# A change to a kernel

A Trainium2 kernel in raw Bass. Each change is traced through the code before it is run; then its result is given, and at the end why.

## The inputs

From the reference program:

~~~python
kernel_name = 'mk_seq_postln_d1_jaxref_r4_af8b33'
~~~

The reference program's inputs, by name, type and shape:

~~~text
L0_attn_x: float32 [8, 1024, 256]
L0_attn_Wq1: float32 [256, 256]
L0_attn_Wq2: float32 [256, 256]
L0_attn_Wk1: float32 [256, 256]
L0_attn_Wk2: float32 [256, 256]
L0_attn_Wv: float32 [512, 256]
L0_attn_Wc: float32 [256, 512]
L0_attn_gn_w: float32 [32]
L0_attn_gn_b: float32 [32]
L0_attn_gamma: float32 [32]
L0_attn_lq1: float32 [16, 1, 1]
L0_attn_lk1: float32 [16, 1, 1]
L0_attn_lq2: float32 [16, 1, 1]
L0_attn_lk2: float32 [16, 1, 1]
L0_ffn_wqkv: float32 [2, 256, 1536]
L0_ffn_q_scale: float32 [2, 64]
L0_ffn_k_scale: float32 [2, 64]
L0_ffn_wo: float32 [2, 512, 256]
L0_ffn_ln_g: float32 [2, 256]
L0_ffn_ln_b: float32 [2, 256]
L0_ffn_w1: float32 [2, 256, 1364]
L0_ffn_b1: float32 [2, 1364]
L0_ffn_w2: float32 [2, 682, 256]
L0_ffn_b2: float32 [2, 256]
~~~

## The kernel

This version passes the check below. Parts that the changes do not touch are left out, as marked.

~~~python
import math
from contextlib import ExitStack
import concourse.bass as bass
from concourse import mybir
F32 = mybir.dt.float32
BF16 = mybir.dt.bfloat16
ALU = mybir.AluOpType
ACT = mybir.ActivationFunctionType
AX_X = mybir.AxisListType.X
P = 128
EPS = 1e-5
NEG = -3.0e38
START = 64
HEADS = 16
# ... lines 15 to 24 left out
LHEADS = 8
LD = 64
WIN = 8
HID = 682
HB = 6
HP = -(-HID // HB)
NORM_SHIFT = 10
def done(n):
    return n + START
def sent(n):
    return 16 * n + START
# ... lines 36 to 44 left out
    for half in range(2):
# ... lines 46 to 50 left out
SLOTS = 2 * len(PIECES) + 1
BESIDE = (4, 4, 3, 3, 3, 2, 2, 3)
T_AT = 6
AHEAD = 2 * SLOTS - 1
def slot_of(k):
    return k + (k >= T_AT)
# ... lines 57 to 62 stand in the diff
        def sb(name, shape, dt):
            n = 2 if dt == BF16 else 4
            for x in shape[1:]:
                n *= x
            at = (top[0] + 31) // 32 * 32
            top[0] = at + n
            return nc.alloc_sbuf_tensor_at(name, shape, dt, offset=at)
        def sem(name):
            s = ctx.enter_context(nc.semaphore(name))
            counters.append(s)
            return s
        counters = []
        ps = ctx.enter_context(nc.psum_tensor("ps", [P, 8, 512], F32))
# ... lines 76 to 81 left out
        identf = sb("identf", [P, P], F32)
# ... lines 83 to 118 left out
        window = sb("window", [P, 2, 256], F32)
# ... lines 120 to 123 left out
        tabc = sb("tabc", [P, WIN, 4, LD], F32)
        tab = sb("tab", [P, WIN, 4, LD], F32)
        scl = sb("scl", [P, 4, LD], F32)
        lnp = sb("lnp", [P, 2, 2], F32)
        b1 = sb("b1", [HP, 2, HB], F32)
# ... lines 129 to 140 stand in the diff
        sm = sb("sm", [P, 2, 2, 256], F32)
        mxw = sb("mxw", [P, 4, 2], F32)
        sumw = sb("sumw", [P, 4, 2], F32)
        ptw = sb("ptw", [P, 2, 4, P], F32)
        ot = sb("ot", [P, 4, 1024], F32)
# ... lines 146 to 201 left out
        k2_ready = sem("k2_ready")
        tab_done = sem("tab_done")
        xin_ready = sem("xin_ready")
        xs_ready = sem("xs_ready")
        xw_ready = sem("xw_ready")
        qk_full = sem("qk_full")
        v_full = sem("v_full")
        vt_done = sem("vt_done")
        sqw_done = sem("sqw_done")
        ssq_done = sem("ssq_done")
# ... lines 212 to 217 stand in the diff
        rot_done = sem("rot_done")
        tq_full = sem("tq_full")
        tq_read = sem("tq_read")
        s_full = sem("s_full")
# ... lines 222 to 225 left out
        t_full = sem("t_full")
        t_read = sem("t_read")
        o_full = sem("o_full")
        o_read = sem("o_read")
        wo_full = sem("wo_full")
        xm_done = sem("xm_done")
# ... lines 232 to 251 left out
        pool_passed = sem("pool_passed")
# ... lines 253 to 256 left out
        def _(sp):
# ... lines 258 to 263 left out
            with sp.Fori(0, nb) as b:
# ... lines 265 to 274 left out
                def max_rows(h):
                    slot = SLOTS - 1 if h == 0 else AHEAD + (h - 1) * SLOTS + (T_AT if h < HEADS - 1 else 0)
# ... lines 277 to 304 left out
            with sp.Fori(0, LAYERS) as l:
# ... lines 306 to 313 left out
                def load(b):
                    lb = l * nb + b
                    sp.wait_ge(xs_ready, done(lb))
                    sp.dma_start(xin[:], d["sx"][bass.ds(lb, 1)].rearrange("a c p t -> p (a c) t")).then_inc(xin_ready, 16)
                def store(b):
                    lb = l * nb + b
# ... lines 320 to 339 left out
        def _(pe):
# ... lines 341 to 343 left out
            def feature_norm(k, src, ready):
                for half in range(2):
                    ready(half)
                    for c in range(2):
                        mmi = pe.matmul(ps[:, 4 + half, :], mean_w[:], src[:, c, half * 512:half * 512 + 512],
                                        start=c == 0, stop=c == 1)
                    mmi.then_inc(mean_full, 1)
                for half in range(2):
                    pe.wait_ge(sq_done, done(k * 2 + half + 1))
                    for c in range(2):
                        mmi = pe.matmul(ps[:, 6 + half, :], mean_w[:], sq[:, c, :], start=c == 0, stop=c == 1)
                    mmi.then_inc(var_full, 1)
            with pe.Fori(0, nb) as b:
# ... lines 357 to 359 left out
                for s in range(QKV_SLOTS):
# ... lines 361 to 367 left out
                    for kc in range(2):
                        if 8 <= s < 16:
                            blk = s - 8
                            mmi = pe.matmul(ps[:, s % 4, :], xt[:, kc, blk * P:(blk + 1) * P], wv[:, kc, :],
                                            start=kc == 0, stop=kc == 1)
                        else:
                            c, n, half = k // 8, k % 8 // 2, k % 2
                            mmi = pe.matmul(ps[:, s % 4, :], wqk[:, kc, n, c, :], xt[:, kc, half * 512:half * 512 + 512],
# ... lines 376 to 390 left out
                def scores(g, u, kb, i):
                    if kb == 0 and i == 0:
                        pe.wait_ge(mrow_ready, sent(2 * g + 2))
                    pe.wait_ge(exp_done, done(g * 16 + 2 * kb + i - 1))
                    for half, lo, hi in halves(kb):
                        mmi = pe.matmul(ps[:, 2 * i + half, lo - half * 512:hi - half * 512],
                                        kt[0:KALL, u, i, kb * P:(kb + 1) * P], qt[0:KALL, u, i, lo:hi],
                                        start=True, stop=True)
                    mmi.then_inc(st_full, 1)
                def values(g, u, kb, n):
                    half, lo, hi = halves(kb)[n]
                    if kb == 0:
                        pe.wait_ge(ev_done, done(g * 2 + (half - 1)))
                    if n == 0:
                        if kb == 0:
                            pe.wait_ge(vs_ready, done(g + 1))
                        pe.wait_ge(masked, done(g * 8 + kb + 1))
                    for q in range(4):
                        i = q % 2
                        w = vs[:, u % 2, kb, i, :] if q < 2 else ones[:]
                        mmi = pe.matmul(ps[32 * q:32 * q + 32, 4 + half, lo - half * 512:hi - half * 512], w,
                                        pt[:, kb % 2, i, lo:hi], start=kb == 0, stop=kb == 4 * half + 3)
                    if n == len(halves(kb)) - 1:
                        mmi.then_inc(pv_done, 1)
                def group(g0, slots, last):
                    for u in range(UNROLL):
# ... lines 417 to 420 left out
                        slot, parity, k = slots + u * SLOTS, 1 + u, 0
                        for kb in range(8):
# ... lines 423 to 425 left out
                            elif one:
                                steps = [(scores, (nxt, un, 0, 0)), (scores, (nxt, un, 0, 1))] + steps
                            if one and not two and kb == 1:
                                max_transpose(nxt, slot, parity)
                            for n, (step, args) in enumerate(steps):
                                step(*args)
                                while two and k < sum(BESIDE[:kb]) + BESIDE[kb] * (n + 1) // len(steps):
                                    if k == T_AT:
                                        max_transpose(nxt, slot + k, parity + k)
                                    piece(g + 2, (u + 2) % UNROLL, k, slot + slot_of(k), parity + slot_of(k))
# ... lines 436 to 442 left out
                scores(h0, 0, 0, 0)
                scores(h0, 0, 0, 1)
                with pe.Fori(0, HEADS // UNROLL - 1) as j:
# ... lines 446 to 449 left out
                for n, (oc, half) in enumerate([(0, 0), (1, 0), (0, 1), (1, 1)]):
                    if n == 0:
                        pe.wait_ge(yn_done, done(b * 4 + 4))
                    for f in range(4):
                        mmi = pe.matmul(ps[:, n, :], wc[:, f, oc * P:(oc + 1) * P], ya[:, f, half * 512:half * 512 + 512],
                                        start=f == 0, stop=f == 3)
# ... lines 456 to 462 stand in the diff
                    lb = pe.snap(l * nb + b)
                    def project(par, n):
                        for kc in range(2):
                            mmi = pe.matmul(ps[:, n, :], xw[:, par, kc, :], wqkv[:, kc, n * 512:n * 512 + 512],
                                            start=kc == 0, stop=kc == 1)
                        return mmi
# ... lines 469 to 548 stand in the diff
                            pe.wait_ge(tq_read, done(W0 + WIN))
                        for f in range(4):
                            mmi = pe.matmul(ps[:, n, :], wo[:, f, oc * P:(oc + 1) * P], ot[:, f, half * 512:half * 512 + 512],
                                            start=f == 0, stop=f == 3)
                        mmi.then_inc(wo_full, 1)
                    for half in range(2):
# ... lines 555 to 561 stand in the diff
                        pe.wait_ge(fs_done, done(lb * 2 + half + 1))
                        for kc in range(2):
                            mmi = pe.matmul(ps[:, 6 + half, :], mean_w[:], sqf[:, kc, :], start=kc == 0, stop=kc == 1)
                        mmi.then_inc(fv_full, 1)
                    for half in range(2):
                        pe.wait_ge(hn_done, done(lb * 4 + 2 * half + 2))
                        for j in range(HB):
                            k = half * HB + j
                            for a, (full, free) in enumerate(((a_full, hh_done), (g_full, ge_done))):
                                if k >= 2:
                                    pe.wait_ge(free, done(lb * 12 + k - 1))
                                for kc in range(2):
                                    mmi = pe.matmul(ps[0:HP, 2 * a + k % 2, :], w1[:, kc, a, j, :],
                                                    cn[:, kc, half * 512:half * 512 + 512], start=kc == 0, stop=kc == 1)
                                mmi.then_inc(full, 1)
                    for half in range(2):
                        pe.wait_ge(hh_done, done(lb * 12 + (half + 1) * HB))
                        for oc in range(2):
                            for j in range(HB):
                                mmi = pe.matmul(ps[:, 4 + 2 * half + oc, :], w2[:, j, oc * P:(oc + 1) * P], hh[:, half, j, :],
                                                start=j == 0, stop=j == HB - 1)
                            mmi.then_inc(w2_full, 1)
                    pe.wait_ge(xo_done, done(lb * 4 + 4))
            with pe.Fori(0, nb) as b:
                feature_norm(b + nb, zc, lambda half: pe.wait_ge(zsum_done, done(b + 1)))
        @block.scalar
        def _(act):
            act.wait_ge(w_ready, sent(N_W))
# ... lines 590 to 603 left out
            with act.Fori(0, nb) as b:
# ... lines 605 to 624 left out
                def exps(g, kb):
                    for i in range(2):
                        act.wait_ge(st_full, done(g * 16 + 2 * kb + i + 1))
                        if i == 0:
                            act.wait_ge(pv_done, done(g * 8 + kb - 1))
                        act.activation(pt[:, kb % 2, i, kb * P:1024],
                                       ps[:, 2 * i:2 * i + 2, :].rearrange("p a q -> p (a q)")[:, kb * P:1024],
                                       ACT.Exp, scale=SCALE).then_inc(exp_done, 1)
                def copy_out(g, half):
# ... lines 634 to 636 left out
                    act.activation(ev[:, half * 512:half * 512 + 512], ps[:, 4 + half, :], ACT.Copy).then_inc(ev_done, 1)
                def invert(g):
                    act.wait_ge(ev_done, done(g * 2 + 2))
                    act.activation(rb[:, :], ev[64:128, :], ACT.Ln).then_inc(ln_done, 1)
                    act.wait_ge(ln_done, done(g + 1))
                    act.activation(rb[:, :], rb[:, :], ACT.Exp, scale=-1.0).then_inc(rb_done, 1)
                def group(g0, first, last):
                    for u in range(UNROLL):
                        g = g0 + u
                        for kb in range(8):
                            exps(g, kb)
# ... lines 648 to 654 left out
                with act.Fori(1, HEADS // UNROLL) as j:
                    group(act.snap(b * HEADS + j * UNROLL), False, False)
                g = act.snap(b * HEADS + HEADS - 1)
                copy_out(g, 1)
                invert(g)
                act.wait_ge(bnag_done, done(b * 4 + 4))
                act.activation(gl[:, :], mv[:, :, 1], ACT.Ln, bias=eps_c[:, 0:1]).then_inc(gl_done, 1)
# ... lines 662 to 734 stand in the diff
                            act.wait_ge(fv_full, done(lb * 2 + half))
                        act.activation(sqf[:, :, :], cn[:, :, half * 512:half * 512 + 512], ACT.Square).then_inc(fs_done, 1)
                        act.wait_ge(fv_full, done(lb * 2 + half + 1))
                        if half:
                            act.wait_ge(fn_done, done(lb * 2 + half))
                        act.activation(rlf[:, :], ps[:, 6 + half, :], ACT.Ln, bias=eps_c[:, 0:1]).then_inc(fl_done, 1)
                        act.wait_ge(fl_done, done(lb * 2 + half + 1))
                        act.activation(rlf[:, :], rlf[:, :], ACT.Exp, scale=-0.5).then_inc(fr_done, 1)
                        act.wait_ge(fn_done, done(lb * 2 + half + 1))
                        for kc in range(2):
                            act.activation(cn[:, kc, half * 512:half * 512 + 512], cn[:, kc, half * 512:half * 512 + 512],
                                           ACT.Identity, scale=lnp[:, 0, kc:kc + 1], bias=lnp[:, 1, kc:kc + 1]).then_inc(hn_done, 1)
                    for k in range(2 * HB):
# ... lines 748 to 753 stand in the diff
        def _(dve):
            dve.memset(mc[:, :, :, :], NEG).then_inc(const_ready, 1)
            dve.memset(kt[96:128, :, :, :], -1.0).then_inc(const_ready, 1)
            dve.wait_ge(w_ready, sent(N_W))
            dve.tensor_copy(ident_b[:], identf[:]).then_inc(ident_ready, 1)
            dve.tensor_tensor(lam_t[:, :, :], lam_in[:, 0:2, :], lam_in[:, 2:4, :], ALU.mult).then_inc(lam_ready, 1)
            dve.wait_ge(lam_ready, done(2))
            dve.tensor_scalar(lam_t[:, :, :], lam_t[:, :, :], 1.0, None, ALU.add).then_inc(lam_ready, 1)
# ... lines 762 to 766 left out
            dve.tensor_scalar(nlam[:, :, :], lam_t[:, 0, :].unsqueeze(2).broadcast_to([P, HEADS, VC]),
                              -LAMBDA_INIT, None, ALU.add).then_inc(lam_ready, 1)
            dve.tensor_tensor(gsc[:, :], gnp[:, 0:2], gnp[:, 2:3].broadcast_to([P, 2]), ALU.mult).then_inc(lam_ready, 1)
            dve.wait_ge(lam_ready, done(7))
            dve.tensor_scalar(gsc[:, :], gsc[:, :], 1.0 - LAMBDA_INIT, None, ALU.mult).then_inc(lam_ready, 1)
            dve.wait_ge(lam_ready, done(8))
            dve.wait_ge(const_ready, done(8))
            def feature_norm(k, src):
                for half in range(2):
                    zh = src[:, :, half * 512:half * 512 + 512]
                    dve.wait_ge(mean_full, done(k * 2 + half + 1))
                    dve.tensor_tensor(zh, zh, ps[:, 4 + half, :].unsqueeze(1).broadcast_to([P, 2, 512]),
# ... lines 779 to 784 left out
            with dve.Fori(0, nb) as b:
# ... lines 786 to 820 left out
                def normalise(g, u):
                    dve.wait_ge(rb_done, done(g + 1))
                    dve.wait_ge(y_ready[u % 2], sent(g - u % 2))
                    dve.tensor_tensor(wy[:, u % 2, :], ev[0:64, :], rb[:, :], ALU.mult).then_inc(wy_done, 1)
# ... lines 825 to 832 left out
                def heads(g0, slots, first, last):
                    for u in range(UNROLL):
                        g = g0 + u
                        slot, parity = slots + u * SLOTS, 1 + u
# ... lines 837 to 854 left out
                normalise(g0 + UNROLL - 1, 1)
                for p in range(2):
                    dve.wait_ge(y_ready[p], sent((b + 1) * HEADS))
                for j in range(4):
                    dve.tensor_tensor(ya[:, j, :], ya[:, j, :], yb[:, j, :], ALU.add).then_inc(ysum_done, 1)
# ... lines 860 to 863 left out
                    dve.sem_inc(dve_passed, 1)
                    dve.bn_aggr(mv[:, j, :], bs[:, j, :, :].rearrange("p a s -> p (a s)")).then_inc(bnag_done, 1)
                dve.wait_ge(gr_done, done(b + 1))
                dve.tensor_scalar(ga[:, :], gl[:, :], gsc[:, 0:1], None, ALU.mult).then_inc(ga_done, 1)
                dve.wait_ge(ga_done, done(b + 1))
                dve.tensor_tensor(gb[:, :], mv[:, :, 0], ga[:, :], ALU.mult).then_inc(gt_done, 1)
                dve.wait_ge(gt_done, done(b + 1))
                dve.tensor_scalar(gb[:, :], gb[:, :], -1.0, gsc[:, 1:2], ALU.mult, ALU.add).then_inc(gb_done, 1)
                dve.wait_ge(gb_done, done(b + 1))
                for j in range(4):
                    dve.tensor_scalar(ya[:, j, :], ya[:, j, :], ga[:, j:j + 1], gb[:, j:j + 1],
                                      ALU.mult, ALU.add).then_inc(yn_done, 1)
                for n, (oc, half) in enumerate([(0, 0), (1, 0), (0, 1), (1, 1)]):
                    dve.wait_ge(out_full, done(b * 4 + n + 1))
                    dve.tensor_tensor(z[:, oc, half * 512:half * 512 + 512], ps[:, n, :],
                                      xt[:, oc, half * 512:half * 512 + 512], ALU.add).then_inc(z_done, 1)
# ... lines 880 to 886 stand in the diff
                dve.wait_ge(tab_done, done(l + 1))
                dve.sem_inc(dve_passed, 1)
# ... lines 889 to 901 stand in the diff
                        if k == 0:
                            dve.wait_ge(rsum_done, done(W))
                            dve.wait_ge(sqw_done, done(W + 1))
                            dve.tensor_tensor(ra[:, :, :, :], src, t[:, :, 0:1, :].broadcast_to([P, 2, LHEADS, LD]),
                                              ALU.mult).then_inc(ra_done, 1)
# ... lines 907 to 975 stand in the diff
                        dve.wait_ge(fr_done, done(lb * 2 + half + 1))
                        dve.tensor_tensor(ch, ch, rlf[:, :].unsqueeze(1).broadcast_to([P, 2, 512]), ALU.mult).then_inc(fn_done, 1)
                    for k in range(2 * HB):
                        dve.wait_ge(a_full, done(lb * 12 + k + 1))
                        dve.wait_ge(ge_done, done(lb * 12 + k + 1))
                        dve.scalar_tensor_tensor(hh[:, k // HB, k % HB, :], ps[0:HP, k % 2, :], b1[:, 0, k % HB:k % HB + 1],
                                                 ge[:, k % 2, :], ALU.add, ALU.mult).then_inc(hh_done, 1)
                    dve.wait_ge(storedb, sent(lb * 2))
                    for half in range(2):
# ... lines 985 to 991 stand in the diff
                dve.wait_ge(z_ready, sent(b * 2 + 2))
                dve.tensor_tensor(zc[:], zc[:], xin[:], ALU.add).then_inc(zsum_done, 1)
                feature_norm(b + nb, zc)
        @block.gpsimd
        def _(pool):
            for s in counters:
                pool.sem_inc(s, START)
# ... lines 999 to 1004 left out
            pool.affine_select(out=causal[:], in_=causal[:], compare_op=ALU.is_ge, fill=NEG, base=512 - P,
                               pattern=[[-1, 512]], channel_multiplier=1).then_inc(const_ready, 1)
            pool.wait_ge(lam_ready, done(8))
            with pool.Fori(0, nb) as b:
# ... lines 1009 to 1014 left out
                def place_values(g, h, par, i):
                    v = va[:, :, bass.ds(h * VC, VC)]
                    if i == 0:
                        pool.wait_ge(pv_done, done((g - 1) * 8))
                        pool.sem_inc(pool_passed, 1)
                        pool.tensor_copy(vs[:, par, :, 0, :], v)
                    else:
                        pool.tensor_tensor(vs[:, par, :, 1, :], v, nlam[:, bass.ds(h, 1), :].broadcast_to([P, 8, VC]),
                                           ALU.mult).then_inc(vs_ready, 1)
# ... lines 1024 to 1026 left out
                def heads(g0, hh, last):
                    for u in range(UNROLL):
                        g = g0 + u
                        for kb in range(8):
                            pool.wait_ge(exp_done, done(g * 16 + 2 * kb + 2))
                            pool.sem_inc(pool_passed, 1)
# ... lines 1033 to 1035 left out
                            if kb < 2 and not (last and u == UNROLL - 1):
                                place_values(g + 1, hh + u + 1, (u + 1) % 2, kb)
                with pool.Fori(0, HEADS // UNROLL - 1) as j:
                    heads(pool.snap(b * HEADS + j * UNROLL), pool.snap(j * UNROLL), False)
                heads(pool.snap(b * HEADS + HEADS - UNROLL), HEADS - UNROLL, True)
            pool.wait_ge(stored, sent(nb * 2))
# ... lines 1042 to 1048 stand in the diff
                                   pattern=[[-1, P]], channel_multiplier=1)
                i = pool.affine_select(out=prev, in_=prev, compare_op=ALU.is_ge, fill=NEG, base=0,
                                       pattern=[[1, P]], channel_multiplier=-1)
            i.then_inc(k2_ready, 1)
            with pool.Fori(0, LAYERS) as l:
                with pool.Fori(0, nb) as b:
                    W0 = pool.snap((l * nb + b) * WIN)
                    def combine(W):
# ... lines 1057 to 1066 stand in the diff
                        pool.sem_inc(pool_passed, 1)
# ... lines 1068 to 1083 stand in the diff
    n = WIN * P
    half = np.arange(0, LD, 2, dtype=f)
    inv = f(1.0) / f(10000.0) ** (half / f(LD))
    t = np.arange(n, dtype=f)
    ang = t[:, None] * inv[None, :]
    base = (half + f(0.4 * LD)) / f(1.4 * LD)
    decay = base[None, :].astype(f) ** ((t - n // 2) / f(64.0))[:, None]
    cos, sin = np.cos(ang), np.sin(ang)
    up = f(2.0 ** NORM_SHIFT)
# ... lines 1093 to 1097 left out
    return tab.reshape(WIN, P, 4, LD).transpose(1, 0, 2, 3)
def layouts(inp):
# ... lines 1100 to 1102 left out
    nb = f["attn_x"].shape[0]
# ... lines 1104 to 1110 left out
    out["lam"] = np.broadcast_to(lam, (P, 4, HEADS))
# ... lines 1112 to 1139 left out
    nb = laid["x"].shape[0]
# ... lines 1141 to 1150 left out
~~~

## The check

Each version is built for the chip and then run in the instruction-level simulator with its race detector on. The run must end, and the outputs must be finite and agree with the reference within bounds. A version can fail by a data race, a semaphore race, a deadlock, NaN or inf, wrong values, a read of memory that it has not written, or a refusal by the build. The simulator fills memory that was never written with NaN and refuses most reads of bytes that still belong to an earlier tile.

## Change 1, to the kernel above

~~~diff
--- before.py
+++ after.py
@@ -57,6 +57,10 @@
 def bank_of(slot):
     return 6 + slot % 2
 QKV_SLOTS = 24
+def keys_slot(W, w):
+    return W * 5 if w == 0 else W * 5 - 1
+def probs_slot(W, hp, last):
+    return W * 5 + hp + (2 if hp == 3 and not last else 1)
 def program(nc, d, nb):
     with ExitStack() as ctx:
         top = [nc.sbuf_base]
@@ -129,12 +133,15 @@
         b2 = sb("b2", [P, 2], F32)
         xin = sb("xin", [P, 2, 1024], F32)
         xs = sb("xs", [P, 2, 1025], F32)
+        xm = sb("xm", [P, 2, 1025], F32)
         xw = sb("xw", [P, 2, 2, P], F32)
         sqw = sb("sqw", [P, 1024], F32)
         ra = sb("ra", [P, 2, LHEADS, LD], F32)
         rr = sb("rr", [P, 2, LHEADS, LD], F32)
         rn = sb("rn", [P, 2 * LHEADS], F32)
+        lnn = sb("lnn", [P, 2 * LHEADS], F32)
         rn2 = sb("rn2", [P, 2 * LHEADS], F32)
+        nt = sb("nt", [P, 2 * LHEADS], F32)
         qp = sb("qp", [P, 2, 4, P], F32)
         kp = sb("kp", [P, 4, 2, P], F32)
         vt = sb("vt", [P, 2, 512], F32)
@@ -212,6 +219,7 @@
         ssc_done = sem("ssc_done")
         lnq_done = sem("lnq_done")
         rn_done = sem("rn_done")
+        nt_done = sem("nt_done")
         ra_done = sem("ra_done")
         rr_done = sem("rr_done")
         rsum_done = sem("rsum_done")
@@ -456,7 +464,7 @@
                     mmi.then_inc(out_full, 1)
                 feature_norm(b, z, lambda half: pe.wait_ge(z_done, done(b * 4 + 2 * half + 2)))
             with pe.Fori(0, LAYERS) as l:
-                pe.wait_ge(k2_ready, done(4))
+                pe.wait_ge(k2_ready, done(5))
                 pe.wait_ge(wl_ready, sent((l + 1) * N_L))
                 pe.sem_inc(pe_passed, 1)
                 with pe.Fori(0, nb) as b:
@@ -469,80 +477,90 @@
                     def queries_keys(W, par):
                         pe.wait_ge(xw_ready, done(W + 1))
                         pe.wait_ge(ra_done, done(W * 3))
+                        pe.wait_ge(sqw_done, done(W))
                         project(par, 0)
                         project(par, 1).then_inc(qk_full, 1)
                     def values(W, par):
                         pe.wait_ge(vt_done, done(W))
                         project(par, 2).then_inc(v_full, 1)
-                    def transpose_qk(W, par):
+                    def transpose_qk(W, w):
                         pe.wait_ge(rot_done, done(W + 1))
+                        pe.wait_ge(t_read, done(keys_slot(W, w)))
+                        for hp in range(4):
+                            mmi = pe.transpose(ps[:, 6, hp * P:(hp + 1) * P],
+                                               rr[:, 1, 2 * hp:2 * hp + 2, :].rearrange("p h e -> p (h e)"), identf[:])
+                        mmi.then_inc(t_full, 1)
+                        pe.wait_ge(tq_read, done(W))
                         for hp in range(4):
                             mmi = pe.transpose(ps[:, 3, hp * P:(hp + 1) * P],
                                                rr[:, 0, 2 * hp:2 * hp + 2, :].rearrange("p h e -> p (h e)"), identf[:])
                         mmi.then_inc(tq_full, 1)
-                        pe.wait_ge(t_read, done(W * 5))
-                        for hp in range(4):
-                            mmi = pe.transpose(ps[:, 6, hp * P:(hp + 1) * P],
-                                               rr[:, 1, 2 * hp:2 * hp + 2, :].rearrange("p h e -> p (h e)"), identf[:])
-                        mmi.then_inc(t_full, 1)
-                    def scores(W, par, hp, first):
+                    def scores(W, w, hp):
+                        first = w == 0
                         if hp == 0:
+                            pe.wait_ge(t_read, done(keys_slot(W, w) + 1))
                             pe.wait_ge(tq_read, done(W + 1))
-                            pe.wait_ge(t_read, done(W * 5 + 1))
                         pe.wait_ge(s_read, done(W * 4 + hp - 1))
                         n = P if first else 256
                         for q in range(2):
                             mmi = pe.matmul(ps[:, 4 + hp % 2, q * 256:q * 256 + n], qp[:, q, hp, :],
                                             kp[:, hp, :, :].rearrange("p a k -> p (a k)")[:, 0:n], start=True, stop=True)
                         mmi.then_inc(s_full, 1)
-                    def transpose_p(W, par, hp, first):
+                    def transpose_p(W, w, hp):
+                        slot = probs_slot(W, hp, w == WIN - 1)
                         pe.wait_ge(p_ready, done(W * 4 + hp + 1))
-                        pe.wait_ge(t_read, done(W * 5 + hp + 1))
+                        pe.wait_ge(t_read, done(slot))
                         for q in range(2):
-                            for a in range(1 if first else 2):
+                            for a in range(1 if w == 0 else 2):
                                 mmi = pe.transpose(ps[:, 6, (2 * q + a) * P:(2 * q + a + 1) * P],
                                                    sm[:, hp % 2, q, a * P:(a + 1) * P], identf[:])
                         mmi.then_inc(t_full, 1)
-                    def weigh(W, par, hp, first):
+                    def weigh(W, w, hp):
+                        n = 1 if w == 0 else 2
                         if hp == 0:
                             pe.wait_ge(vt_done, done(W + 1))
                             pe.wait_ge(o_read, done(W))
-                        pe.wait_ge(t_read, done(W * 5 + hp + 2))
-                        for a in range(1 if first else 2):
+                        pe.wait_ge(t_read, done(probs_slot(W, hp, w == WIN - 1) + 1))
+                        for a in range(n):
                             for q in range(2):
                                 mmi = pe.matmul(ps[64 * q:64 * q + 64, 7, hp * P:(hp + 1) * P],
                                                 vt[:, a, (2 * hp + q) * LD:(2 * hp + q + 1) * LD],
-                                                ptw[:, hp % 2, 2 * q + a, :], start=a == 0, stop=first or a == 1)
+                                                ptw[:, hp % 2, 2 * q + a, :], start=a == 0, stop=a == n - 1)
                         mmi.then_inc(o_full, 1)
-                    def attend(W, par, first=False, last=False):
-                        if not last:
-                            queries_keys(W + 1, 1 - par)
-                        scores(W, par, 0, first)
-                        scores(W, par, 1, first)
-                        if not last:
-                            values(W + 1, 1 - par)
-                        transpose_p(W, par, 0, first)
-                        scores(W, par, 2, first)
-                        weigh(W, par, 0, first)
-                        transpose_p(W, par, 1, first)
-                        scores(W, par, 3, first)
-                        weigh(W, par, 1, first)
-                        transpose_p(W, par, 2, first)
-                        weigh(W, par, 2, first)
-                        transpose_p(W, par, 3, first)
-                        weigh(W, par, 3, first)
-                        if not last:
-                            transpose_qk(W + 1, 1 - par)
+                    def attend(W, w):
+                        par, more = w % 2, w < WIN - 1
+                        values(W, par)
+                        transpose_p(W, w, 0)
+                        scores(W, w, 2)
+                        weigh(W, w, 0)
+                        transpose_p(W, w, 1)
+                        if w < WIN - 2:
+                            queries_keys(W + 2, par)
+                        scores(W, w, 3)
+                        weigh(W, w, 1)
+                        transpose_p(W, w, 2)
+                        if more:
+                            transpose_qk(W + 1, w + 1)
+                        weigh(W, w, 2)
+                        transpose_p(W, w, 3)
+                        if more:
+                            scores(W + 1, w + 1, 0)
+                        weigh(W, w, 3)
+                        if more:
+                            scores(W + 1, w + 1, 1)
                     W0 = pe.snap(lb * WIN)
                     queries_keys(W0, 0)
-                    values(W0, 0)
+                    queries_keys(W0 + 1, 1)
                     transpose_qk(W0, 0)
-                    attend(W0, 0, first=True)
-                    with pe.Fori(0, WIN // 2 - 1) as j:
+                    scores(W0, 0, 0)
+                    scores(W0, 0, 1)
+                    attend(W0, 0)
+                    with pe.Fori(0, 2) as j:
                         W1 = pe.snap(W0 + j * 2 + 1)
                         attend(W1, 1)
-                        attend(W1 + 1, 0)
-                    attend(W0 + (WIN - 1), 1, last=True)
+                        attend(W1 + 1, 2)
+                    for w in (5, 6, 7):
+                        attend(W0 + w, w)
                     for n, (oc, half) in enumerate([(0, 0), (1, 0), (0, 1), (1, 1)]):
                         if n == 0:
                             pe.wait_ge(o_read, done(W0 + WIN))
@@ -555,7 +573,7 @@
                         pe.wait_ge(xm_done, done(lb * 4 + 2 * half + 2))
                         for kc in range(2):
                             mmi = pe.matmul(ps[:, 4 + half, :], mean_w[:],
-                                            xs[:, kc, 1 - kc + half * 512:1 - kc + half * 512 + 512],
+                                            xm[:, kc, 1 - kc + half * 512:1 - kc + half * 512 + 512],
                                             start=kc == 0, stop=kc == 1)
                         mmi.then_inc(fm_full, 1)
                     for half in range(2):
@@ -662,73 +680,77 @@
                 act.wait_ge(gl_done, done(b + 1))
                 act.activation(gl[:, :], gl[:, :], ACT.Exp, scale=-0.5).then_inc(gr_done, 1)
                 feature_norm(b, z)
-            act.preload_act_table_set("natural_log_exp_and_others")
             with act.Fori(0, LAYERS) as l:
                 act.wait_ge(wl_ready, sent((l + 1) * N_L))
-                act.wait_ge(k2_ready, done(4))
+                act.wait_ge(k2_ready, done(5))
                 with act.Fori(0, nb) as b:
+                    act.preload_act_table_set("natural_log_exp_and_others")
                     lb = act.snap(l * nb + b)
                     def squares(W):
                         act.wait_ge(qk_full, done(W + 1))
                         act.activation(sqw[:, :], ps[:, 0:2, :].rearrange("p a q -> p (a q)"), ACT.Square).then_inc(sqw_done, 1)
                     def inverse_norms(W):
                         act.wait_ge(ssc_done, done(W + 1))
-                        act.activation(rn[:, :], rn[:, :], ACT.Ln, scale=float(2 ** (2 * NORM_SHIFT))).then_inc(lnq_done, 1)
+                        act.activation(lnn[:, :], rn[:, :], ACT.Ln).then_inc(lnq_done, 1)
                         act.wait_ge(lnq_done, done(W + 1))
-                        act.activation(rn2[:, :], rn[:, :], ACT.Exp, scale=-0.5).then_inc(rn_done, 1)
+                        act.wait_ge(rot_done, done(W))
+                        act.activation(rn2[:, :], lnn[:, :], ACT.Exp, scale=-0.5).then_inc(rn_done, 1)
                     def values(W, par):
                         act.wait_ge(v_full, done(W + 1))
                         act.wait_ge(o_full, done(W * 4))
                         act.activation(vt[:, par, :], ps[:, 2, :], ACT.Copy).then_inc(vt_done, 1)
-                    def place_qk(W, par):
+                    def place_qk(W, w):
+                        act.wait_ge(t_full, done(keys_slot(W, w) + 1))
+                        act.activation(kp[:, :, w % 2, :], ps[:, 6, :].rearrange("p (a k) -> p a k", a=4), ACT.Copy).then_inc(t_read, 1)
                         act.wait_ge(tq_full, done(W + 1))
                         for q in range(2):
                             rows = slice(64 * q, 64 * q + 64)
                             i = act.activation(qp[rows, q, :, :], ps[rows, 3, :].rearrange("p (a k) -> p a k", a=4), ACT.Copy)
                         i.then_inc(tq_read, 1)
-                        act.wait_ge(t_full, done(W * 5 + 1))
-                        act.activation(kp[:, :, par, :], ps[:, 6, :].rearrange("p (a k) -> p a k", a=4), ACT.Copy).then_inc(t_read, 1)
-                    def exps(W, hp, first):
+                    def exps(W, w, hp):
                         act.wait_ge(s_read, done(W * 4 + hp + 1))
-                        n = P if first else 256
+                        n = P if w == 0 else 256
                         for q in range(2):
                             i = act.activation(sm[:, hp % 2, q, 0:n], sm[:, hp % 2, q, 0:n], ACT.Exp, scale=-1.0,
                                                bias=mxw[:, hp, q:q + 1], accum_out=sumw[:, hp, q:q + 1])
                         i.then_inc(e_done, 1)
-                    def place_p(W, hp, first):
-                        act.wait_ge(t_full, done(W * 5 + hp + 2))
+                    def place_p(W, w, hp):
+                        act.wait_ge(t_full, done(probs_slot(W, hp, w == WIN - 1) + 1))
                         act.wait_ge(o_full, done(W * 4 + hp - 1))
-                        n = 1 if first else 2
+                        n = 1 if w == 0 else 2
                         act.activation(ptw[:, hp % 2, :, :].rearrange("p (q a) k -> p q a k", q=2)[:, :, 0:n, :],
                                        ps[:, 6, :].rearrange("p (q a k) -> p q a k", q=2, a=2)[:, :, 0:n, :],
                                        ACT.Copy).then_inc(t_read, 1)
-                    def attend(W, par, first=False, last=False):
-                        if not last:
-                            squares(W + 1)
-                        exps(W, 0, first)
-                        if not last:
-                            inverse_norms(W + 1)
-                        exps(W, 1, first)
-                        place_p(W, 0, first)
-                        exps(W, 2, first)
-                        place_p(W, 1, first)
-                        exps(W, 3, first)
-                        place_p(W, 2, first)
-                        place_p(W, 3, first)
-                        if not last:
-                            values(W + 1, 1 - par)
-                            place_qk(W + 1, 1 - par)
+                    def attend(W, w):
+                        more = w < WIN - 1
+                        exps(W, w, 0)
+                        exps(W, w, 1)
+                        values(W, w % 2)
+                        place_p(W, w, 0)
+                        exps(W, w, 2)
+                        place_p(W, w, 1)
+                        if w < WIN - 2:
+                            squares(W + 2)
+                        place_p(W, w, 2)
+                        exps(W, w, 3)
+                        if more:
+                            place_qk(W + 1, w + 1)
+                        place_p(W, w, 3)
+                        if w < WIN - 2:
+                            inverse_norms(W + 2)
                     W0 = act.snap(lb * WIN)
                     squares(W0)
                     inverse_norms(W0)
-                    values(W0, 0)
+                    squares(W0 + 1)
                     place_qk(W0, 0)
-                    attend(W0, 0, first=True)
-                    with act.Fori(0, WIN // 2 - 1) as j:
+                    inverse_norms(W0 + 1)
+                    attend(W0, 0)
+                    with act.Fori(0, 2) as j:
                         W1 = act.snap(W0 + j * 2 + 1)
                         attend(W1, 1)
-                        attend(W1 + 1, 0)
-                    attend(W0 + (WIN - 1), 1, last=True)
+                        attend(W1 + 1, 2)
+                    for w in (5, 6, 7):
+                        attend(W0 + w, w)
                     for half in range(2):
                         act.wait_ge(fc_done, done(lb * 4 + 2 * half + 2))
                         if half:
@@ -748,6 +770,7 @@
                         act.wait_ge(g_full, done(lb * 12 + k + 1))
                         act.wait_ge(hh_done, done(lb * 12 + k - 1))
                         act.activation(ge[:, k % 2, :], ps[0:HP, 2 + k % 2, :], ACT.Gelu, bias=b1[:, 1, k % HB:k % HB + 1]).then_inc(ge_done, 1)
+            act.preload_act_table_set("natural_log_exp_and_others")
             with act.Fori(0, nb) as b:
                 feature_norm(b + nb, zc)
         @block.vector
@@ -880,7 +903,7 @@
                 feature_norm(b, z)
             with dve.Fori(0, LAYERS) as l:
                 dve.wait_ge(wl_ready, sent((l + 1) * N_L))
-                dve.wait_ge(k2_ready, done(4))
+                dve.wait_ge(k2_ready, done(5))
                 dve.tensor_tensor(tab[:, :, :, :].rearrange("p w a e -> p w (a e)"), tabc[:, :, :, :].rearrange("p w a e -> p w (a e)"),
                                   scl[:, :, :].rearrange("p a e -> p (a e)").unsqueeze(1).broadcast_to([P, WIN, 4 * LD]),
                                   ALU.mult).then_inc(tab_done, 1)
@@ -889,13 +912,13 @@
                 with dve.Fori(0, nb) as b:
                     lb = dve.snap(l * nb + b)
                     W0 = dve.snap(lb * WIN)
-                    dve.wait_ge(xin_ready, sent(lb + 1))
-                    dve.tensor_copy(xs[:, :, 1:1025], xin[:, :, :]).then_inc(xs_ready, 1)
                     def norms(W):
                         dve.wait_ge(sqw_done, done(W + 1))
+                        dve.wait_ge(rot_done, done(W))
                         dve.reduce_sum(rn[:, :], sqw[:, :].rearrange("p (h e) -> p h e", e=LD), AX_X).then_inc(ssq_done, 1)
                         dve.wait_ge(ssq_done, done(W + 1))
-                        dve.tensor_scalar(rn[:, :], rn[:, :], 1e-24, None, ALU.max).then_inc(ssc_done, 1)
+                        dve.tensor_scalar(rn[:, :], rn[:, :], 1e-24, float(2 ** (2 * NORM_SHIFT)),
+                                          ALU.max, ALU.mult).then_inc(ssc_done, 1)
                     def rotate(w, W, k):
                         src = ps[:, 0:2, :].rearrange("p a (h e) -> p a h e", e=LD)
                         t = tab[:, bass.ds(w, 1), :, :].rearrange("p w (a s) e -> p (w a) s e", s=2)
@@ -907,69 +930,71 @@
                         else:
                             if k == 1:
                                 dve.wait_ge(tq_full, done(W))
-                                dve.wait_ge(t_full, done(W * 5 - 4))
                             lo, frm = (0, 32) if k == 1 else (32, 0)
                             dve.tensor_tensor(rr[:, :, :, lo:lo + 32], src[:, :, :, frm:frm + 32],
                                               t[:, :, 1:2, lo:lo + 32].broadcast_to([P, 2, LHEADS, 32]),
                                               ALU.mult).then_inc(ra_done, 1)
-                    def largest(W, par, hp, first):
+                    def largest(W, w, hp):
                         dve.wait_ge(s_full, done(W * 4 + hp + 1))
-                        dve.wait_ge(t_full, done(W * 5 + hp))
+                        dve.wait_ge(t_full, done(W * 5 + (-1, 1, 2, 3)[hp]))
                         dve.sem_inc(dve_passed, 1)
-                        n = P if first else 256
+                        n = P if w == 0 else 256
                         for q in range(2):
                             i = dve.tensor_tensor_reduce(out=sm[:, hp % 2, q, 0:n], in0=ps[:, 4 + hp % 2, q * 256:q * 256 + n],
-                                                         in1=window[:, par, 0:n], scale=-1.0, scalar=-NEG,
+                                                         in1=window[:, w % 2, 0:n], scale=-1.0, scalar=-NEG,
                                                          op0=ALU.add, op1=ALU.min, accum_out=mxw[:, hp, q:q + 1])
                         i.then_inc(s_read, 1)
-                    def normalise(W, hp, first):
+                    def normalise(W, w, hp):
                         dve.wait_ge(e_done, done(W * 4 + hp + 1))
                         dve.reciprocal(sumw[:, hp, :], sumw[:, hp, :]).then_inc(rc_done, 1)
                         dve.wait_ge(rc_done, done(W * 4 + hp + 1))
-                        n = P if first else 256
+                        n = P if w == 0 else 256
                         for q in range(2):
                             i = dve.tensor_scalar(sm[:, hp % 2, q, 0:n], sm[:, hp % 2, q, 0:n], sumw[:, hp, q:q + 1], None, ALU.mult)
                         i.then_inc(p_ready, 1)
-                    def attend(w, W, par, first=False, last=False):
-                        nx = not last
-                        largest(W, par, 0, first)
-                        if nx:
-                            norms(W + 1)
-                        largest(W, par, 1, first)
-                        if nx:
-                            rotate(w + 1, W + 1, 0)
-                        normalise(W, 0, first)
-                        largest(W, par, 2, first)
-                        if nx:
-                            rotate(w + 1, W + 1, 1)
-                        normalise(W, 1, first)
-                        largest(W, par, 3, first)
-                        if nx:
-                            rotate(w + 1, W + 1, 2)
-                        normalise(W, 2, first)
-                        normalise(W, 3, first)
+                    def attend(W, w, at):
+                        largest(W, w, 1)
+                        normalise(W, w, 0)
+                        normalise(W, w, 1)
+                        largest(W, w, 2)
+                        normalise(W, w, 2)
+                        largest(W, w, 3)
+                        if w < WIN - 2:
+                            norms(W + 2)
+                        normalise(W, w, 3)
+                        if w < WIN - 2:
+                            for k in range(3):
+                                rotate(at + 2, W + 2, k)
+                        if w < WIN - 1:
+                            largest(W + 1, w + 1, 0)
                         dve.wait_ge(o_full, done(W * 4 + 4))
-                        dve.tensor_copy(ot[:, :, bass.ds(w * P, P)], ps[:, 7, :].rearrange("p (a q) -> p a q", a=4)).then_inc(o_read, 1)
-                    norms(W0)
+                        dve.tensor_copy(ot[:, :, bass.ds(at * P, P)], ps[:, 7, :].rearrange("p (a q) -> p a q", a=4)).then_inc(o_read, 1)
                     for k in range(3):
                         rotate(0, W0, k)
-                    attend(0, W0, 0, first=True)
-                    with dve.Fori(0, WIN // 2 - 1) as j:
+                    norms(W0)
+                    rotate(1, W0 + 1, 0)
+                    norms(W0 + 1)
+                    rotate(1, W0 + 1, 1)
+                    rotate(1, W0 + 1, 2)
+                    largest(W0, 0, 0)
+                    attend(W0, 0, 0)
+                    with dve.Fori(0, 2) as j:
                         odd = dve.snap(j * 2 + 1)
                         W1 = dve.snap(W0 + odd)
-                        attend(odd, W1, 1)
-                        attend(odd + 1, W1 + 1, 0)
-                    attend(WIN - 1, W0 + (WIN - 1), 1, last=True)
+                        attend(W1, 1, odd)
+                        attend(W1 + 1, 2, odd + 1)
+                    for w in (5, 6, 7):
+                        attend(W0 + w, w, w)
                     for n, (oc, half) in enumerate([(0, 0), (1, 0), (0, 1), (1, 1)]):
                         dve.wait_ge(wo_full, done(lb * 4 + n + 1))
                         xh = xs[:, oc, 1 + half * 512:1 + half * 512 + 512]
-                        dve.tensor_tensor(xh, ps[:, n, :], xh, ALU.add).then_inc(xm_done, 1)
+                        dve.tensor_tensor(xm[:, oc, 1 + half * 512:1 + half * 512 + 512], ps[:, n, :], xh, ALU.add).then_inc(xm_done, 1)
                     dve.wait_ge(xm_done, done(lb * 4 + 4))
                     for half in range(2):
                         dve.wait_ge(fm_full, done(lb * 2 + half + 1))
                         for kc in range(2):
                             dve.tensor_tensor(cn[:, kc, half * 512:half * 512 + 512],
-                                              xs[:, kc, 1 - kc + half * 512:1 - kc + half * 512 + 512],
+                                              xm[:, kc, 1 - kc + half * 512:1 - kc + half * 512 + 512],
                                               ps[:, 4 + half, :], ALU.subtract).then_inc(fc_done, 1)
                     for half in range(2):
                         ch = cn[:, :, half * 512:half * 512 + 512]
@@ -985,7 +1010,7 @@
                         for oc in range(2):
                             dve.wait_ge(w2_full, done(lb * 4 + half * 2 + oc + 1))
                             dve.scalar_tensor_tensor(xo[:, oc, half * 512:half * 512 + 512], ps[:, 4 + 2 * half + oc, :],
-                                                     b2[:, oc:oc + 1], xs[:, oc, 1 + half * 512:1 + half * 512 + 512],
+                                                     b2[:, oc:oc + 1], xm[:, oc, 1 + half * 512:1 + half * 512 + 512],
                                                      ALU.add, ALU.add).then_inc(xo_done, 1)
                     dve.wait_ge(xo_done, done(lb * 4 + 4))
             with dve.Fori(0, nb) as b:
@@ -1042,7 +1067,8 @@
             pool.memset(window[:], 0.0).then_inc(k2_ready, 1)
             pool.memset(qp[:], 0.0).then_inc(k2_ready, 1)
             pool.memset(xs[:, :, 0:1], 0.0).then_inc(k2_ready, 1)
-            pool.wait_ge(k2_ready, done(3))
+            pool.memset(xm[:, :, 0:1], 0.0).then_inc(k2_ready, 1)
+            pool.wait_ge(k2_ready, done(4))
             for par in range(2):
                 own, prev = window[:, par, par * P:(par + 1) * P], window[:, par, (1 - par) * P:(2 - par) * P]
                 pool.affine_select(out=own, in_=own, compare_op=ALU.is_ge, fill=NEG, base=0,
@@ -1057,10 +1083,19 @@
                         pool.wait_ge(ra_done, done(W * 3 + 3))
                         flat = lambda t: t[:, :, :, :].rearrange("p a h e -> p (a h e)")
                         pool.tensor_tensor(flat(rr), flat(ra), flat(rr), ALU.add).then_inc(rsum_done, 1)
+                        pool.wait_ge(rn_done, done(W + 1))
+                        pool.tensor_tensor(nt[:, :], rn2[:, :], rn2[:, :], ALU.mult).then_inc(nt_done, 1)
+                        pool.wait_ge(nt_done, done(W * 4 + 1))
+                        pool.tensor_tensor(nt[:, :], nt[:, :], rn[:, :], ALU.mult).then_inc(nt_done, 1)
+                        pool.wait_ge(nt_done, done(W * 4 + 2))
+                        pool.sem_inc(pool_passed, 1)
+                        pool.tensor_scalar(nt[:, :], nt[:, :], -0.5, 1.5, ALU.mult, ALU.add).then_inc(nt_done, 1)
+                        pool.wait_ge(nt_done, done(W * 4 + 3))
+                        pool.tensor_tensor(nt[:, :], nt[:, :], rn2[:, :], ALU.mult).then_inc(nt_done, 1)
+                        pool.wait_ge(nt_done, done(W * 4 + 4))
                         pool.wait_ge(rsum_done, done(W + 1))
-                        pool.wait_ge(rn_done, done(W + 1))
                         r3 = rr[:, :, :, :].rearrange("p a h e -> p (a h) e")
-                        pool.tensor_tensor(r3, r3, rn2[:, :].unsqueeze(2).broadcast_to([P, 2 * LHEADS, LD]),
+                        pool.tensor_tensor(r3, r3, nt[:, :].unsqueeze(2).broadcast_to([P, 2 * LHEADS, LD]),
                                            ALU.mult).then_inc(rot_done, 1)
                     def tokens(w, W, par):
                         pool.wait_ge(v_full, done(W - 1))
@@ -1068,16 +1103,20 @@
                         for kc in range(2):
                             i = pool.tensor_copy(xw[:, par, kc, :], xs[:, kc, bass.ds(w * P + (1 - kc), P)])
                         i.then_inc(xw_ready, 1)
+                    pool.wait_ge(xin_ready, sent(l * nb + b + 1))
+                    pool.wait_ge(xm_done, done((l * nb + b) * 4))
+                    pool.sem_inc(pool_passed, 1)
+                    pool.tensor_copy(xs[:, :, 1:1025], xin[:, :, :]).then_inc(xs_ready, 1)
                     pool.wait_ge(xs_ready, done(l * nb + b + 1))
                     tokens(0, W0, 0)
                     tokens(1, W0 + 1, 1)
+                    combine(W0)
                     with pool.Fori(0, WIN // 2 - 1) as j:
                         w = pool.snap(j * 2)
                         W = pool.snap(W0 + w)
                         for par in range(2):
-                            combine(W + par)
+                            combine(W + (par + 1))
                             tokens(w + (par + 2), W + (par + 2), par)
-                    combine(W0 + (WIN - 2))
                     combine(W0 + (WIN - 1))
 def rotary_tables(np):
     f = np.float32
~~~

### Trace

1. The hunks, in order.
- Helpers `keys_slot` and `probs_slot`: positions on `t_full`/`t_read`.
- SBUF: `xm`, `lnn`, `nt` added. Semaphore: `nt_done` added.
- PE: `k2_ready` target becomes 5. `queries_keys` gains a `sqw_done` wait. Key transposes (bank 6) go before query transposes (bank 3). `attend` is reordered with lookahead 2, and the mean matmul reads `xm`.
- ACT: table preload moves. `lnn` is the Ln output, `rn2` waits on `rot_done`, `attend` is reordered.
- DVE: the `xs` copy is removed, `norms` scales by 2^20, `largest` gets new `t_full` targets, the order changes, and the residual goes to `xm`.
- Pool: `xm` memset, Newton step on `nt`, `xs` copy, combine one window ahead.

2. Slots on bank 6. PE order in `attend(W)` is p0, p1, p2, keys(W+1), p3. With W=0: keys 0 at slot 0, p0..p2 at 1, 2, 3, keys(1) = 5*1-1 = 4, p3 = 0+3+2 = 5. W=1: p0 at 6, p1 at 7, p2 at 8, keys(2) at 9, p3 at 10. W=7: p0..p2 at 36..38, p3 = 35+3+1 = 39; the next batch's keys take 5*8 = 40. No gap and no repeat. ACT runs `place_p` 0, 1, 2, `place_qk(W+1)`, `place_p` 3, the same order. The writer waits `done(slot)` on `t_read`, the reader `done(slot + 1)` on `t_full`. Bank 6 never has PE and ACT on it together.

3. Does `largest` overwrite `sm` before its transpose? Targets are 5W+(-1,1,2,3).
- hp 2 needs p0 at slot 5W+1, count 5W+2: matches.
- hp 3 needs p1, count 5W+3: matches.
- hp 0 needs the previous p2, slot 5W-2, count 5W-1: matches.
- hp 1 needs the previous p3, slot 5W, count 5W+1: matches. For w=0 that p3 is at 5W-1 and the target also covers the keys, which PE transposes before `scores(W0, 0, 1)`.

4. Banks 0 and 1. `queries_keys(W)` waits `ra_done` 3W and `sqw_done` W, so DVE and ACT have finished with window W-1. `rotate` k=0 waits `sqw_done` W+1, so ACT's Square has ended before DVE reads the bank. Bank 2: `vt_done` W. Bank 3: `tq_read` W. Banks 4 and 5: `s_read` 4W+hp-1; for `scores(W+1,0)` that is 4W+3, the read of hp 2 from the same bank. Bank 7: `o_read` W before `weigh` 0.

5. Can `squares(W0+1)` overwrite `sqw` before `norms(W0)` reads it? At the batch start DVE runs the three rotates of W0 before `norms(W0)`, so `ra_done` 3(W0+1) alone does not protect it. ACT, however, runs `inverse_norms(W0)` first, and its `wait_ge(ssc_done, done(W + 1))` follows the reduction. Closed. Later windows run `norms` before their rotates, and PE's `ra_done` wait covers them.

6. `rn`, `lnn`, `rn2`, `nt`. `norms(W)` waits `rot_done` W, after combine(W-1) read `rn`. `lnn` is rewritten only after `ssc_done` W+1, itself after `rot_done` W and hence after the earlier Exp. `rn2` has its own `rot_done` wait. `nt` is rewritten after `rn_done` W+1, which follows `rot_done` W, so the old broadcast read is complete. Each Newton step waits the previous count, 4W+1 to 4W+4. Every one keeps to its own partitions.

7. `rr`: `rotate` k=1 dropped its `t_full` wait. Key transposes now precede query transposes, and the Trainium skill's TensorE page says matmuls complete in program order, so `tq_full` W covers both. `ra` is protected by `rsum_done` W.

8. Value of the Newton step: rn = 2^20·max(s,1e-24), rn2 ≈ rn^-1/2, then rn2·(1.5 - 0.5·rn2²·rn). That refines rn^-1/2 with the same 2^-10 factor as before. At the floor, rn is about 1e-18 and rn2² about 1e18, both finite.

9. Deadlock at the start, W0=0. Pool: tokens 0, 1, combine 0. PE: qk 0; ACT: squares 0; DVE: rotates 0, `norms(0)`; ACT: inverse 0; Pool: combine 0 gives `rot_done` 1. PE: qk 1 after `ra_done` 3; ACT: squares 1; DVE: rotate(1,0), then `norms(1)` on `rot_done` 1. PE transposes 0, ACT `place_qk(0)` then inverse 1, DVE rotates k=1,2 on `tq_full` 1, then `largest(0,0)`. Moves on.

10. Middle trip, W=3. `queries_keys(5)` needs `xw_ready` 6, so tokens(5), behind combine(4). Combine(4) needs the rotates and inverse norms issued in attend(2), both there. tokens(5) needs `v_full` 4, given by `values(3)`, first in PE's attend(3). ACT's squares 5 sits before `place_p` 2 and PE issues qk 5 before p2. `norms(5)` waits `rot_done` 5, which is combine(4). `transpose_qk(4)` also needs combine(4). `exps` 3 needs `largest` 3, behind normalise 2 and `exps` 2, none of which needs a later item. The `ot` copy follows `largest(4,0)`; PE reaches `scores(4,0)` and then `weigh(3,3)` without `o_read` 4. No cycle.

11. Last windows: w=6 and w=7 skip work for W+2; w=7 skips keys and `scores` for W+1. Combine runs 0, then 1..6, then 7: eight. tokens runs 0..7. Fori(0,2) covers 1..4, then 5, 6, 7. `rotate(at + 2)` peaks at 7, inside WIN. Literal w=1,2 gives the right parity.

12. `kp` and `qp`: `place_qk(W+1)` follows `exps(W,3)`, whose `s_read` implies all scores of W. `vt[par]` is rewritten after `o_full` 4W. `ptw` uses `o_full` 4W+hp-1. `sumw` and `mxw` are rewritten only after DVE passed the matching `e_done`, with transposes behind it.

13. `xs`/`xm`: Pool's copy waits `xin_ready` and `xm_done` 4·lb. Every printed later residual read (mean, centre, `xo`) moved to `xm`, so nothing printed still reads old `xs`. `xm` column 0 is written by the memset; columns 1..1024 by four adds. PE half 0 reads after count 2, half 1 after 4, with kc=1 starting at column 512 from half 0. Rewriting `xm` follows the `xo_done` wait. `k2_ready` now sums 4 memsets plus 1 select = 5, matching the PE, ACT and DVE waits.

14. Operands: in the changed code Pool touches only SBUF, fp32. ACT's Ln, Exp, Square and Copy work under the preloaded set; Gelu comes later in the body, and the preload now repeats each trip. The new SBUF buffers take 8200+64+64 bytes; the allocations left out prevent a total. Whether omitted lines alias these buffers with the first phase cannot be told, but Pool waits on `stored` before its first second-phase write.

15. Weighing: no ordering, count or value fault appears. The riskiest new access is ACT's write of `sqw` for W0+1 while DVE still owes the W0 reduction; `act.wait_ge(ssc_done, done(W + 1))` closes it. What remains is unseen space and aliasing. The forecast is a pass.

Verdict before the run: it passes the check (chance of passing: 84 in 100).

### Result

The version passed the check.

## Why change 1 passed

A near version failed with a data race:

~~~text
PsumBankConflict: PSUM bank conflict (core 0): Activation READ(ps) and the earlier DVE READ(ps) both use PSUM bank 0, partitions 0-31, and nothing orders them: the earlier instruction is DVE instruction #6150 and engine Activation is only synchronized with DVE instructions through #6146.
Prior Instruction I-8039 : DVE TensorTensor out=[dt.float32@rr_105_set+32:[[1024, 128], [64, 16], [1, 32]]] in=[dt.float32@ps_set:[[4096, 128], [64, 16], [1, 32]], dt.float32@tab_94_set+96:[[2048, 128], [128, 2], [0, 8], [1, 32]]] op=AluOpType.mult  update:S[ra_done]++1
[cut]
~~~

From that version to this one (the hunks that bear on the fault; 9 others are left out):

~~~diff
--- before.py
+++ after.py
@@ -929,5 +925,5 @@
                         if k == 0:
                             dve.wait_ge(rsum_done, done(W))
-                            dve.wait_ge(qk_full, done(W + 1))
+                            dve.wait_ge(sqw_done, done(W + 1))
                             dve.tensor_tensor(ra[:, :, :, :], src, t[:, :, 0:1, :].broadcast_to([P, 2, LHEADS, LD]),
                                               ALU.mult).then_inc(ra_done, 1)
~~~

The tightest place is PSUM banks 0 and 1. `squares(W)` on ACT and the three `rotate` calls on DVE read the same projections. Change 1 puts the three rotates of W0 ahead of `norms(W0)`, so the `sqw_done` wait in `norms` no longer stands before them.

What separates the two readers is the wait in `rotate`, k == 0: `dve.wait_ge(sqw_done, done(W + 1))`. It lets DVE start only after Square has ended, and k = 1 and 2 follow on the same queue. The next Square waits on `qk_full`; the projection before it waits on `ra_done` 3W, which closes the other direction.

The near version waited there on `qk_full`, the increment that also releases Square. The named DVE instruction writes `rr` from +32 and reads `ps` from column 0, which is k = 2. Inside `attend`, k = 2 came after `norms`, so the batch-start rotates are the likely site. The Activation reader is cut from the message; `squares` is the likely one.

The deciding rule comes from both the message and the Trainium skill's PSUM page: two engines on one bank and quadrant collide even when both only read.

On a chip. No chip run of this version is shown, and a pass in the simulator leaves that open.

The trace in hindsight. The forecast was right. Step 4 decided it: "`rotate` k=0 waits `sqw_done` W+1, so ACT's Square has ended before DVE reads the bank", the very line the near version lacked. Step 15 ranked the `sqw` write as riskier, though its closing line is valid.

Step 5 is false in "Later windows run `norms` before their rotates": for W0+1, `rotate(1, W0 + 1, 0)` comes before `norms(W0 + 1)`. Its conclusion holds, since k = 1 and 2 follow `norms` and PE waits for all three.

Step 14 left total space and aliasing to omitted lines; the pass settles the build's space and shows no aliasing fault in the simulator.

To carry over. When reordering puts one engine's PSUM reads ahead of a step whose wait used to cover them, check that the reads carry their own wait on the other engine's completion, not on the matmul that releases both, even if both only read.
